# A change to a kernel

A Trainium2 kernel in raw Bass. Each change is traced through the code before it is run; then its result is given, and at the end why.

## The inputs

From the reference program:

~~~python
kernel_name = 'mk_xattn_seq_d4_seqx_r8_bd4a74'
~~~

The reference program's inputs, by name, type and shape:

~~~text
x: float32 [4, 256, 128]
ctx_1024: float32 [4, 256, 128]
mask_Bx1x1xS2_if1: int32 [4, 1, 1, 256]
mask_1x1xSxS2_ik0: int32 [1, 1, 256, 256]
mask_BxS2_ik0: int32 [4, 256]
L0_xattn_Wq1: float32 [16, 128, 8]
L0_xattn_Wk1: float32 [16, 128, 8]
L0_xattn_Wv1: float32 [16, 128, 8]
L0_xattn_Wq2: float32 [16, 128, 8]
L0_xattn_Wk2: float32 [16, 128, 8]
L0_xattn_Wv2: float32 [16, 128, 8]
L0_xattn_ln1_g: float32 [128]
L0_xattn_ln1_b: float32 [128]
L0_xattn_ln2_g: float32 [128]
L0_xattn_ln2_b: float32 [128]
L0_xattn_ln3_g: float32 [128]
L0_xattn_ln3_b: float32 [128]
L0_xattn_fc1_w: float32 [128, 128]
L0_xattn_fc1_b: float32 [128]
L0_xattn_fc2_w: float32 [128, 128]
L0_xattn_fc2_b: float32 [128]
L1_xattn_ln_g: float32 [128]
L1_xattn_ln_b: float32 [128]
L1_xattn_wq: float32 [128, 1024]
L1_xattn_bq: float32 [1024]
L1_xattn_wkv: float32 [128, 2048]
L1_xattn_bkv: float32 [2048]
L1_xattn_wo: float32 [1024, 128]
L1_xattn_bo: float32 [128]
L2_xattn_Wq1: float32 [128, 128]
L2_xattn_bq1: float32 [128]
L2_xattn_Wk1: float32 [128, 128]
L2_xattn_bk1: float32 [128]
L2_xattn_Wv1: float32 [128, 128]
L2_xattn_bv1: float32 [128]
L2_xattn_Wo1: float32 [128, 128]
L2_xattn_bo1: float32 [128]
L2_xattn_Wq2: float32 [128, 128]
L2_xattn_bq2: float32 [128]
L2_xattn_Wk2: float32 [128, 128]
L2_xattn_bk2: float32 [128]
L2_xattn_Wv2: float32 [128, 128]
L2_xattn_bv2: float32 [128]
L2_xattn_Wo2: float32 [128, 128]
L2_xattn_bo2: float32 [128]
L2_xattn_Wf1: float32 [512, 128]
L2_xattn_bf1: float32 [512]
L2_xattn_Wf2: float32 [128, 512]
L2_xattn_bf2: float32 [128]
L2_xattn_g1: float32 [128]
L2_xattn_be1: float32 [128]
L2_xattn_g2: float32 [128]
L2_xattn_be2: float32 [128]
L2_xattn_g3: float32 [128]
L2_xattn_be3: float32 [128]
L3_xattn_edge_fea: float32 [1]
L3_xattn_wq: float32 [128, 128]
L3_xattn_bq: float32 [128]
L3_xattn_wk: float32 [128, 128]
L3_xattn_bk: float32 [128]
L3_xattn_wv: float32 [128, 128]
L3_xattn_bv: float32 [128]
L3_xattn_gamma: float32 [128]
L3_xattn_beta: float32 [128]
~~~

## The kernel

This version passes the check below. Parts that the changes do not touch are left out, as marked.

~~~python
from contextlib import ExitStack
import numpy as np
import concourse.bass as bass
from concourse import mybir
F32 = mybir.dt.float32
BF16 = mybir.dt.bfloat16
I32 = mybir.dt.int32
ALU = mybir.AluOpType
ACT = mybir.ActivationFunctionType
AX = mybir.AxisListType
P = 128
B, S, D, H = 4, 256, 128, 16
DK = D // H
HS = 64
T = S // P
EPS = 1e-5
NEG = -(2.0 ** 126)
CAP = 2.0 ** 125
PAD = float(-2 ** 32 + 1)
PARTS = 3
# ... lines 21 to 24 left out
RING = 3
L0S, L0C, L1, L2S, L2C, L3 = range(6)
LAYERS = [L0S, L0C, L1, L2S, L2C, L3]
STEPS = [(layer, b) for layer in LAYERS for b in range(B)]
N = len(STEPS)
CAUSAL = (L0S, L1)
UNITS = 8
WEIGHTS = [("L0.q1", 128), ("L0.k1", 128), ("L0.v1", 128), ("L0.q2", 128), ("L0.k2", 128), ("L0.v2", 128),
           ("L0.fc1", 128), ("L0.fc2", 128), ("L1.q", 1024), ("L1.k", 1024), ("L1.v", 1024), ("L1.o", 1024),
           ("L2.q1", 128), ("L2.k1", 128), ("L2.v1", 128), ("L2.o1", 128),
           ("L2.q2", 128), ("L2.k2", 128), ("L2.v2", 128), ("L2.o2", 128), ("L2.f1", 512), ("L2.f2", 512),
# ... lines 36 to 46 stand in the diff
    for name, n in table:
        found[name] = (at, at + n)
# ... lines 49 to 61 left out
R_AT, R_N = offsets(ROWS)
# ... lines 63 to 67 left out
def narrow(n):
    return 0 <= n < N and STEPS[n][0] != L1
def wide(n):
    return 0 <= n < N and STEPS[n][0] == L1
# ... lines 72 to 110 stand in the diff
            if narrow(k + 1):
                plan.append(("s", k + 1, u))
            plan += pieces_at(k, u)
            if 0 <= k < N:
# ... lines 115 to 121 stand in the diff
def score_banks(n, v):
    g, t = divmod(v, T)
    if STEPS[n][0] in CAUSAL and t == 0:
        return [(t, 4 * g, 4, P)]
# ... lines 126 to 136 stand in the diff
    with ExitStack() as stack:
# ... lines 138 to 141 left out
        def sem(name):
            return stack.enter_context(nc.semaphore(name))
        w_sb = sb("w_sb", [P, RESIDENT + P])
        row_sb = sb("row_sb", [P, R_N])
# ... lines 146 to 153 left out
        v_sb = [sb(f"v_sb{b}", [P, T, H, 32]) for b in range(B)]
# ... lines 155 to 161 left out
        negmax = [sb(f"negmax{i}", [P, T, H]) for i in range(2)]
        nm_rest = sb("nm_rest", [P, T, 8])
        nm_parts = [sb(f"nm_parts{i}", [P, T, PARTS, 8], BF16) for i in range(2)]
        nm_rows = [sb(f"nm_rows{i}", [PARTS * 8, S], BF16) for i in range(2)]
        nm1 = sb("nm1", [P, T, 2])
        nm1_rest = sb("nm1_rest", [P, T, 2])
# ... lines 168 to 173 left out
        src_rows = sb("src_rows", [H, B, S], BF16)
        zero_row = sb("zero_row", [H, S], BF16)
        pad_row = sb("pad_row", [H, S], BF16)
        tgt_bias = sb("tgt_bias", [P, T, S], BF16)
        tgt_bias_t = sb("tgt_bias_t", [P, T, S], BF16)
        raw = [t[:, :, :].rearrange("p t n -> p (t n)") for t in v1_sb]
        int_tgt = raw[0][:, 0:4 * S].bitcast(I32).rearrange("p (w t k) -> p w t k", w=2, t=T)
        int_src = raw[0][0:H, 4 * S:8 * S].bitcast(I32).rearrange("p (b k) -> p b k", b=B)
        int_key = raw[1][:, 0:S].bitcast(I32)
        key_f = raw[1][:, S:2 * S]
        const_f = raw[1][:, 2 * S:2 * S + K_N - K_F32]
        key_min = sb("key_min", [P, 1])
        q_gate = sb("q_gate", [P, 1])
        q_gate_bias = sb("q_gate_bias", [P, 1])
        o_sb = sb("o_sb", [P, 4, S])
        res = [[sb(f"res{b}_{i}", [P, T, D]) for i in range(2)] for b in range(B)]
        ctx_sb = [sb(f"ctx_sb{b}", [P, T, D]) for b in range(B)]
        x_turned = [sb(f"x_turned{b}", [P, S]) for b in range(B)]
        ctx_turned = [sb(f"ctx_turned{b}", [P, S]) for b in range(B)]
        ctxm_turned = [sb(f"ctxm_turned{b}", [P, S]) for b in range(B)]
        kvn_turned = [sb(f"kvn_turned{b}", [P, S]) for b in range(B)]
        z_sb = sb("z_sb", [P, T, D])
        z_turned = sb("z_turned", [P, S])
        y_sb = sb("y_sb", [P, T, D])
        xh_sb = sb("xh_sb", [P, T, D])
        kvn_sb = sb("kvn_sb", [P, T, D])
# ... lines 200 to 203 left out
        mean_var = sb("mean_var", [P, T, 2])
        var_eps = sb("var_eps", [P, T])
        rstd = sb("rstd", [P, T])
        minus_half = sb("minus_half", [P, T])
        absmax = sb("absmax", [P, T])
        live0 = [sb(f"live0_{b}", [P, T]) for b in range(B)]
        live1 = [sb(f"live1_{b}", [P, T]) for b in range(B)]
# ... lines 211 to 213 left out
        m_ps = psum("m_ps", [P, 512])
        m_bf = m_ps[:, :].bitcast(BF16)
        small_loaded = sem("small_loaded")
        rows_loaded = sem("rows_loaded")
        ctx_t_loaded = sem("ctx_t_loaded")
# ... lines 219 to 224 stand in the diff
        dve_step = sem("dve_step")
        pool_step = sem("pool_step")
        stack_blank = [sem(f"stack_blank{i}") for i in range(RING)]
        v_blank = sem("v_blank")
        blank = sem("blank")
        consts_ready = sem("consts_ready")
        masks_ready = sem("masks_ready")
        work_full = sem("work_full")
        work_free = sem("work_free")
        s_full = sem("s_full")
        s_free = sem("s_free")
        st_full = sem("st_full")
        exp_done = sem("exp_done")
        pv_done = sem("pv_done")
# ... lines 239 to 242 left out
        stacked = [sem(f"stacked{i}") for i in range(RING)]
        key_row_ready = sem("key_row_ready")
        nm_parts_ready = sem("nm_parts_ready")
        nm_stacked = [sem(f"nm_stacked{i}") for i in range(2)]
        nm1_parts_ready = sem("nm1_parts_ready")
        x_ready = sem("x_ready")
        kv_ready = sem("kv_ready")
        y_ready = sem("y_ready")
        var_ready = sem("var_ready")
        rstd_ready = sem("rstd_ready")
        result_ready = sem("result_ready")
        stored = sem("stored")
        bounce = [nc.dram_tensor(f"bounce{i}", [2, PARTS, P, S], BF16, kind="Internal").ap() for i in range(2)]
# ... lines 256 to 258 left out
        def R(name, a=0, n=None):
            lo, hi = R_AT[name]
            return row_sb[:, lo + a:(hi if n is None else lo + a + n)]
        def R2(name):
            return R(name).unsqueeze(1).to_broadcast([P, T, D])
        def C(name, i=0):
            lo = C_AT[name][0] + i
            return col_sb[:, lo:lo + 1]
# ... lines 267 to 269 left out
            return const_bf[:, K_AT[name][0] - K_BF:K_AT[name][1] - K_BF]
        def by_head(ap, heads):
            return ap.unsqueeze(1).to_broadcast([ap.shape[0], heads, ap.shape[1]])
# ... lines 273 to 282 stand in the diff
            sp.dma_start(x_turned[0][:, :], x_t[:, 0:S]).then_inc(x0_loaded, 16)
            sp.dma_start(w_sb[:, W_CUTS[0]:W_CUTS[1]], weights[:, W_CUTS[0]:W_CUTS[1]]).then_inc(w_loaded[0], 16)
            sp.dma_start(const_sb[:, :], consts[:, 0:K_F32]).then_inc(small_loaded, 16)
            sp.dma_start(const_f, consts[:, K_F32:K_N]).then_inc(small_loaded, 16)
            sp.dma_start(col_sb[:, :], cols).then_inc(small_loaded, 16)
            def blank_stack(i):
                for t in (q_stack[i], k_stack[i]):
                    rows_ = t[PARTS * PARTS * DK:ALL_ROWS, :, :].rearrange("p h q -> p (h q)").bitcast(F32)
                    sp.dma_start(rows_, fixed_rows).then_inc(stack_blank[i], 16)
            blank_stack(0)
            for b in range(1, B):
# ... lines 294 to 314 stand in the diff
                    sp.wait_ge(pv_done, UNITS * NARROW[j - RING] + UNITS)
                sp.wait_ge(bounced[j % 2], 16 * (j // 2 + 1))
                src = bounce[j % 2]
                for a in range(PARTS):
                    part = src[0, a].rearrange("(d h) q -> d (h q)", h=H)
                    sp.dma_start(q_stack[slot][24 * a:24 * a + 24, :, :].rearrange("p h q -> p (h q)"),
                                 part.unsqueeze(0).to_broadcast([PARTS, DK, H * S])).then_inc(stacked[slot], 16)
                every = src[1].rearrange("a (d h) q -> (a d) (h q)", h=H)
                sp.dma_start(k_stack[slot][0:72, :, :].rearrange("p h q -> p (h q)"),
                             every.unsqueeze(0).to_broadcast([PARTS, PARTS * DK, H * S])).then_inc(stacked[slot], 16)
                sp.dma_start(k_stack[slot][MASK_ROW:MASK_ROW + 1, :, :], row).then_inc(stacked[slot], 16)
            blank_stack(1)
            blank_stack(2)
            def late_weights(x):
                for name in LATE[x]:
# ... lines 330 to 336 stand in the diff
                        late_weights("first")
                    elif n == step_of(L2S, 0):
                        sp.wait_ge(work_full, WORK[("v", 2 * B - 1, 0)] + 1)
# ... lines 340 to 353 left out
        def _(pool):
            steps = [0]
            def then(ins):
                steps[0] += 1
                ins.then_inc(pool_step, 1)
                pool.wait_ge(pool_step, steps[0])
# ... lines 360 to 365 left out
            then(nc.gpsimd.memset(ones[:, :], 1.0))
# ... lines 367 to 393 stand in the diff
                return nc.tensor.matmul(o, lhs, rhs, start=start, stop=True, skip_group_check=True)
# ... lines 395 to 397 left out
            def bias(o, rhs):
# ... lines 399 to 401 left out
            def scores(n, v):
# ... lines 403 to 405 left out
                if v == 0:
# ... lines 407 to 413 stand in the diff
                    if i >= 2:
                        pe.wait_ge(s_free, i - 1)
# ... lines 416 to 521 left out
            def piece(kind, n, u):
# ... lines 523 to 574 left out
                if kind == "out":
# ... lines 576 to 585 left out
                    for t in range(T):
                        last = mm(m_ps[:, t * P:(t + 1) * P], z_turned[:, t * P:(t + 1) * P],
                                  W("L2.o1" if layer == L2S else "L2.o2"), t == 0)
                    return last
                if kind == "x_turn":
                    pe.wait_ge(x_ready, X_TURNS[n])
                    r = res[b][x_buffer(layer)]
                    for t in range(T):
                        last = turn(m_ps[:, t * P:(t + 1) * P], r[:, t, :])
                    if layer == L0S:
                        for t in range(T):
# ... lines 597 to 603 stand in the diff
                if kind == "ff1":
# ... lines 605 to 624 left out
                if kind.startswith("v1_"):
                    t, half = divmod(int(kind[-1]), 2)
# ... lines 627 to 629 left out
                raise ValueError(kind)
# ... lines 631 to 636 stand in the diff
                    times_v(n, u)
# ... lines 638 to 648 left out
        def _(act):
            def full(kind, n, u=0):
                act.wait_ge(work_full, WORK[(kind, n, u)] + 1)
            def biased(o, i, c):
                return nc.scalar.activation(o, i, ACT.Identity, bias=c, scale=1.0)
            act.wait_ge(small_loaded, 48)
            for kind, n, u in PLAN:
# ... lines 656 to 675 left out
                elif kind == "qk":
# ... lines 677 to 684 left out
                    if layer in (L0S, L0C):
                        both = m_ps[:, :].rearrange("p (w q) -> p w q", w=2)
                        nc.scalar.activation(first, both, ACT.Copy)
                        nc.scalar.activation(q[:, :, :], both, ACT.Copy).then_inc(work_free, 1)
# ... lines 689 to 695 stand in the diff
                                                     bias=q_gate_bias[:, :], scale=q_gate[:, :])
                            else:
                                biased(o[:, 0, :], m_ps[:, 0:S], C(bq))
                            ins = biased(o[:, 1, :], m_ps[:, S:2 * S], C(bk))
# ... lines 700 to 711 left out
                elif kind == "qk1":
# ... lines 713 to 718 left out
                    for e in range(2):
                        half = slice(HS * e, HS * e + HS)
                        lo = C_AT["L1.bq"][0] + u
# ... lines 722 to 730 stand in the diff
                        nc.scalar.activation(ctxm_turned[b][:, :], m_ps[:, S:2 * S], ACT.Copy)
                    nc.scalar.activation(x_turned[b][:, :], m_ps[:, 0:S], ACT.Copy).then_inc(work_free, 1)
# ... lines 733 to 746 left out
        def _(dve):
            steps = [0]
            def then(ins):
                steps[0] += 1
                ins.then_inc(dve_step, 1)
                dve.wait_ge(dve_step, steps[0])
            def full(kind, n, u=0):
                dve.wait_ge(work_full, WORK[(kind, n, u)] + 1)
            v = nc.vector
# ... lines 756 to 791 stand in the diff
                if sem_of is None:
                    then(ins)
                else:
                    ins.then_inc(sem_of, 1)
# ... lines 796 to 827 stand in the diff
                        i = SBANK[("s1", n, u, x)]
# ... lines 829 to 835 left out
                        dve.wait_ge(blank, 1)
# ... lines 837 to 843 stand in the diff
                    then(v.reciprocal(rec1[:, :], o_ps[:, S:2 * S]))
# ... lines 845 to 854 stand in the diff
                        v.tensor_scalar(q0_own[:, :], K("own_head"), q[:, 0, 0:1], None, ALU.mult).then_inc(q0_ready, 1)
# ... lines 856 to 858 left out
                elif kind == "count":
# ... lines 860 to 864 left out
                    dve.wait_ge(work_free, after_use(kind, n))
                    then(v.tensor_reduce(length[:, :], nonzero[:, :], AX.X, ALU.add))
# ... lines 867 to 887 stand in the diff
                    if kind == "v1_0" and b >= 2:
                        dve.wait_ge(pv_done, UNITS * (n - 2) + UNITS)
                    v.tensor_tensor(v1_sb[b % 2][:, t, half * 512:half * 512 + 512], m_ps[:, :],
                                    R("L1.bv", half * 512, 512), ALU.add).then_inc(work_free, 1)
                elif kind in ("turn0", "turn1"):
# ... lines 893 to 896 left out
                    if t == 0 and layer in (L2S, L2C) and Z_TURNS[n] > 1:
                        last = [m for m in Z_TURNS if m < n][-1]
# ... lines 899 to 978 stand in the diff
    c[:, slice(*K_AT["ident"])] = np.eye(P)
# ... lines 980 to 993 left out
def kernel(**inputs):
# ... lines 995 to 1003 left out
    def l2(name):
        return a[f"L2_xattn_{name}"]
    def l3(name):
        return a[f"L3_xattn_{name}"]
# ... lines 1008 to 1011 left out
    for i in "12":
# ... lines 1013 to 1016 left out
        w[f"L2.k{i}"] = by_depth(l2(f"Wk{i}").T)
# ... lines 1018 to 1025 stand in the diff
        r[f"L2.g{i}"], r[f"L2.be{i}"] = l2(f"g{i}"), l2(f"be{i}")
    def depth_col(v):
        return v.reshape(H, DK).T.reshape(P, 1)
# ... lines 1029 to 1035 stand in the diff
        "weights": np.concatenate([w[name] for name, _ in WEIGHTS], axis=1),
        "rows": np.concatenate([r[name] for name, _ in ROWS]).reshape(1, R_N),
# ... lines 1038 to 1050 left out
~~~

## The check

Each version is built for the chip and then run in the instruction-level simulator with its race detector on. The run must end, and the outputs must be finite and agree with the reference within bounds. A version can fail by a data race, a semaphore race, a deadlock, NaN or inf, wrong values, a read of memory that it has not written, or a refusal by the build. The simulator fills memory that was never written with NaN and refuses most reads of bytes that still belong to an earlier tile.

## Change 1, to the kernel above

~~~diff
--- before.py
+++ after.py
@@ -36,11 +36,10 @@
            ("L3.q", 128), ("L3.k", 128), ("L3.v", 128)]
 ROWS = [("L0.g1", 128), ("L0.b1", 128), ("L0.g2", 128), ("L0.b2", 128), ("L0.g3", 128), ("L0.b3", 128),
         ("L0.fc2b", 128), ("L1.g", 128), ("L1.b", 128), ("L1.bv", 1024), ("L1.bo", 128),
-        ("L2.bv1", 128), ("L2.bo1", 128), ("L2.g1", 128), ("L2.be1", 128),
-        ("L2.bv2", 128), ("L2.bo2", 128), ("L2.g2", 128), ("L2.be2", 128),
+        ("L2.bo1", 128), ("L2.g1", 128), ("L2.be1", 128), ("L2.bo2", 128), ("L2.g2", 128), ("L2.be2", 128),
         ("L2.bf2", 128), ("L2.g3", 128), ("L2.be3", 128), ("L3.bv", 128), ("L3.g", 128), ("L3.b", 128)]
 COLS = [("L0.fc1b", 1), ("L1.bq", 8), ("L1.bk", 8), ("L2.bq1", 1), ("L2.bk1", 1), ("L2.bq2", 1), ("L2.bk2", 1),
-        ("L2.bf1", 4), ("L3.bq", 1), ("L3.bk", 1)]
+        ("L2.bf1", 4), ("L2.bv1", 1), ("L2.bv2", 1), ("L3.bq", 1), ("L3.bk", 1)]
 CONSTS = [("own_head", 16), ("key", 256), ("ident", 128), ("causal", 128), ("causalT", 128), ("pick", 256)]
 def offsets(table):
     at, found = 0, {}
@@ -72,39 +71,49 @@
 NARROW = [n for n in range(N) if narrow(n)]
 ORD = {n: j for j, n in enumerate(NARROW)}
 TAILS = {
-    L0S: [("turn0", 0), ("turn1", 0.5), ("x_turn", 4), ("kv_turn", 6)],
-    L0C: [("turn0", 0), ("turn1", 0.5), ("x_turn", 3), ("ff1", 4), ("ff2", 5), ("y_turn", 9)],
+    L0S: [("turn0", 0), ("turn1", 1.5), ("sum", 2), ("norm", 3), ("live", 4.5), ("x_turn", 6)],
+    L0C: [("turn0", 0), ("turn1", 1.5), ("sum", 2), ("norm", 3), ("x_turn", 4), ("ff1", 5.5), ("ff2", 6.5),
+          ("norm2", 7.5), ("again", 8.5), ("norm3", 9.5), ("y_turn", 10)],
     L1: [("out", 0), ("x_turn", 1)],
-    L2S: [("turn0", 0), ("turn1", 0.5), ("z_turn", 1.5), ("out", 2.5), ("x_turn", 5)],
-    L2C: [("turn0", 0), ("turn1", 0.5), ("z_turn", 1.5), ("out", 2.5), ("x_turn", 5), ("ff1a", 5.5), ("ff1b", 6),
-          ("ff2", 7), ("y_turn", 9)],
-    L3: [("turn0", 0), ("turn1", 0.5)],
+    L2S: [("turn0", 0), ("turn1", 1.5), ("z_turn", 2), ("out", 3), ("norm", 4), ("x_turn", 5.5)],
+    L2C: [("turn0", 0), ("turn1", 1.5), ("z_turn", 2), ("out", 3), ("norm", 4), ("x_turn", 5.5),
+          ("ff1a", 6), ("ff1b", 6.5), ("ff2", 7.5), ("norm2", 8.5), ("y_turn", 9.5)],
+    L3: [("turn0", 0), ("turn1", 1.5), ("sum", 2), ("norm", 3)],
 }
-BEFORE_WIDE = [("turn0", 0), ("turn1", 0.5), ("x_turn", 2), ("ff1", 3), ("ff2", 4), ("y_turn", 5)]
+BEFORE_WIDE = [("turn0", 0), ("turn1", 1), ("sum", 2), ("norm", 2.5), ("x_turn", 3), ("ff1", 3.5), ("ff2", 4),
+               ("norm2", 4.5), ("again", 5), ("norm3", 5.5), ("y_turn", 6)]
+NO_BANK = ("st", "pv", "s", "s1", "sum", "norm", "live", "norm2", "again", "norm3", "split", "kv_sum", "kv_norm",
+           "masks")
 def pieces_at(k, at):
     got = []
+    for n, half, p in ((k, 1, 1), (k + 1, 0, 5)):
+        if narrow(n) and p == at:
+            got.append(("nm", n, half))
     for n, place in ((k - 2, at + UNITS), (k - 1, at)):
         if 0 <= n < N:
             tail = BEFORE_WIDE if STEPS[n] == (L0C, B - 1) else TAILS[STEPS[n][0]]
             got += [(name, n, 0) for name, p in tail if p == place]
     if narrow(k + 2):
         counted = STEPS[k + 2][0] in (L0S, L0C)
-        got += [(name, k + 2, 0) for name, p in (("qk", 2), ("count", 3), ("v", 3.5))
+        got += [(name, k + 2, 0) for name, p in (("qk", 2.5), ("split", 3.5), ("count", 4.5), ("v", 5.5))
                 if p == at and (name != "count" or counted)]
+    if wide(k + 2):
+        places = (3.5, 4.5, 5.5) if narrow(k) else (6.5, 7, 7.5)
+        got += [(name, k + 2, 0) for name, p in zip(("kv_sum", "kv_norm", "kv_turn"), places) if p == at]
     if wide(k + 1):
         got += [(f"v1_{i}", k + 1, 0) for i, p in enumerate((1, 3, 5, 7)) if p == at]
-    for n, half, p in ((k + 1, 0, 5), (k, 1, 1)):
-        if narrow(n) and p == at:
-            got.append(("nm", n, half))
+    if k == B - 1 and at in MASKS_AT:
+        got.append(("masks", k, MASKS_AT.index(at)))
     return got
+MASKS_AT = (0.5, 5.5, 6.5, 7.5)
 def make_plan():
     plan = []
     for k in range(-2, N + 2):
         for u in range(UNITS):
             i = UNITS * k + u
-            for name, ahead in (("qk1", 3), ("s1", 2)):
+            for name, ahead in (("s1", 2), ("qk1", 3)):
                 n, p = divmod(i + ahead, UNITS)
-                if i >= 0 and wide(n):
+                if wide(n):
                     plan.append((name, n, p))
             if 0 <= i + 1 < UNITS * N:
                 plan.append(("st", *divmod(i + 1, UNITS)))
@@ -115,7 +124,7 @@
                 plan.append(("pv", k, u))
             plan += pieces_at(k, u + 0.5)
             n, p = divmod(i + 2, UNITS)
-            if i >= 0 and wide(n):
+            if wide(n):
                 plan.append(("nm1", n, p))
     return plan
 PLAN = make_plan()
@@ -126,11 +135,15 @@
     return [(t, 4 * g + 2 * x, 2, S) for x in range(2)]
 def number(events):
     return {e: i for i, e in enumerate(events)}
-WORK = number([e for e in PLAN if e[0] not in ("st", "pv", "s", "s1")])
+WORK = number([e for e in PLAN if e[0] not in NO_BANK])
 SBANK = number([(kind, n, v, x) for kind, n, v in PLAN if kind in ("s", "s1")
                 for x in range(len(score_banks(n, v)) if kind == "s" else 2)])
 def after_use(kind, n, u=0):
     return WORK[(kind, n, u)] + 1
+NORMS = number([e for e in PLAN if e[0] in ("sum", "again", "kv_sum", "ff2") or e[0] == "out" and narrow(e[1])])
+ADDED = {("y_turn", L0C): (1, "L1.bo"), ("x_turn", L1): (0, "L2.bo1"), ("x_turn", L2S): (1, "L2.bo2"),
+         ("x_turn", L2C): (0, "L2.bf2"), ("y_turn", L2C): (1, "L3.bv")}
+ADDS = number([(kind, STEPS[n]) for kind, n, _ in PLAN if 0 <= n < N and (kind, STEPS[n][0]) in ADDED])
 OUSE = number([(n, h) for n in range(N) for h in range(UNITS if wide(n) else 2)])
 def attention_stack_program(nc, x, x_t, ctx, ctx_t, weights, rows, cols, consts, fixed_rows, src_mask, tgt_mask, tgt_mask_t,
                             key_mask, out):
@@ -219,6 +232,8 @@
         x0_loaded = sem("x0_loaded")
         x_loaded = sem("x_loaded")
         tok_loaded = sem("tok_loaded")
+        ctx_loaded = sem("ctx_loaded")
+        bias_added = sem("bias_added")
         w_loaded = [sem(f"w_loaded{i}") for i in range(len(W_CUTS) - 1)]
         late_loaded = {x: sem(f"late_loaded_{x}") for x in LATE}
         masks_loaded = sem("masks_loaded")
@@ -273,10 +288,16 @@
         def has(name):
             return {n: i + 1 for i, n in enumerate(n for n in range(N) if (name, n, 0) in WORK)}
         X_TURNS, Y_TURNS, Z_TURNS = has("x_turn"), has("y_turn"), has("z_turn")
-        KV_TURNS, COUNTS = has("kv_turn"), has("count")
+        COUNTS = has("count")
         def step_of(layer, b):
             return STEPS.index((layer, b))
         STARTS_IN = {L0S: 0, L0C: 1, L1: 1, L2S: 0, L2C: 1, L3: 1}
+        def split(engine, then_, src, rest_, p):
+            then_(engine.tensor_scalar(src, src, CAP, None, ALU.min))
+            then_(engine.tensor_copy(p(0), src))
+            then_(engine.tensor_tensor(rest_, src, p(0), ALU.subtract))
+            then_(engine.tensor_copy(p(1), rest_))
+            return engine.tensor_tensor(p(2), rest_, p(1), ALU.subtract)
         block = stack.enter_context(nc.Block())
         @block.sync
         def _(sp):
@@ -294,21 +315,22 @@
                 sp.dma_start(x_turned[b][:, :], x_t[:, b * S:(b + 1) * S]).then_inc(x_loaded, 16)
             for b in range(B):
                 sp.dma_start(res[b][0][:, :, :], x[b].rearrange("(t p) d -> p t d", p=P)).then_inc(tok_loaded, 16)
-                sp.dma_start(ctx_sb[b][:, :, :], ctx[b].rearrange("(t p) d -> p t d", p=P)).then_inc(tok_loaded, 16)
-            def stack_step(n):
-                j, layer, b = ORD[n], *STEPS[n]
-                slot = j % RING
+            def store_parts(n):
+                j = ORD[n]
                 sp.wait_ge(parts_ready, j + 1)
                 if j >= 2:
                     sp.wait_ge(stacked[(j - 2) % RING], 16 * 5 * ((j - 2) // RING + 1))
                 sp.dma_start(bounce[j % 2].rearrange("w a p q -> p (w a) q"),
                              parts[j % 2][:, :, :, :].rearrange("p w a q -> p (w a) q")).then_inc(bounced[j % 2], 16)
+            def stack_step(n):
+                j, layer, b = ORD[n], *STEPS[n]
+                slot = j % RING
                 if layer in (L0S, L0C):
                     sp.wait_ge(key_row_ready, COUNTS[n])
                     row = key_row[b][:, :]
                 else:
                     if j == ORD[step_of(L2S, 0)]:
-                        sp.wait_ge(masks_ready, 1)
+                        sp.wait_ge(masks_ready, len(MASKS_AT))
                     row = {L2S: zero_row[:, :], L2C: src_rows[:, b, :], L3: pad_row[:, :]}[layer]
                 sp.wait_ge(stack_blank[slot], 32)
                 if j >= RING:
@@ -330,7 +352,9 @@
                     lo, hi = W_AT[name]
                     sp.dma_start(W(name), weights[:, lo:hi]).then_inc(late_loaded[x], 16)
             for kind, n, half in PLAN:
-                if kind == "v" and narrow(n):
+                if kind == "split":
+                    store_parts(n)
+                elif kind == "v":
                     stack_step(n)
                     if n == B:
                         sp.wait_ge(work_full, WORK[("v", B - 1, 0)] + 1)
@@ -367,27 +391,43 @@
             then(nc.gpsimd.memset(nm1_parts[:, :, :], 0.0))
             nc.gpsimd.memset(minus_half[:, :], -0.5).then_inc(blank, 1)
             pool.wait_ge(blank, 1)
+            for b in range(B):
+                pool.dma_start(ctx_sb[b][:, :, :], ctx[b].rearrange("(t p) d -> p t d", p=P)).then_inc(ctx_loaded, 16)
+            pool.wait_ge(stacked[0], 16 * 5)
+            pool.dma_start(row_sb[:, :], rows.to_broadcast([P, R_N])).then_inc(rows_loaded, 16)
             for i in range(1, len(W_CUTS) - 1):
                 a, z = W_CUTS[i], W_CUTS[i + 1]
                 pool.dma_start(w_sb[:, a:z], weights[:, a:z]).then_inc(w_loaded[i], 16)
-            pool.dma_start(row_sb[:, :], rows.to_broadcast([P, R_N])).then_inc(rows_loaded, 16)
-            for b in range(B):
-                pool.dma_start(ctx_turned[b][:, :], ctx_t[:, b * S:(b + 1) * S]).then_inc(ctx_t_loaded, 16)
-            pool.dma_start(int_src[:, :, :], src_mask.to_broadcast([H, B * S])).then_inc(masks_loaded, 16)
-            pool.dma_start(int_tgt[:, 0, :, :], tgt_mask.rearrange("(t p) k -> p t k", p=P)).then_inc(masks_loaded, 16)
-            pool.dma_start(int_tgt[:, 1, :, :], tgt_mask_t.rearrange("(t p) k -> p t k", p=P)).then_inc(masks_loaded, 16)
-            for d in range(DK):
-                pool.dma_start(int_key[H * d:H * d + H, :],
-                               key_mask.unsqueeze(1).to_broadcast([B, H // B, S])).then_inc(masks_loaded, 16)
-            norms = [0]
-            def inverse_root():
-                norms[0] += 1
-                pool.wait_ge(var_ready, norms[0])
-                then(nc.gpsimd.tensor_scalar(var_eps[:, :], mean_var[:, :, 1], EPS, None, ALU.add))
-                nc.gpsimd.tensor_tensor(rstd[:, :], var_eps[:, :], minus_half[:, :], ALU.pow).then_inc(rstd_ready, 1)
-            for kind, n, _ in PLAN:
-                for _ in range(norms_after(kind, n)):
-                    inverse_root()
+            def other_loads():
+                pool.dma_start(int_src[:, :, :], src_mask.to_broadcast([H, B * S])).then_inc(masks_loaded, 16)
+                for i, m in enumerate((tgt_mask, tgt_mask_t)):
+                    pool.dma_start(int_tgt[:, i, :, :], m.rearrange("(t p) k -> p t k", p=P)).then_inc(masks_loaded, 16)
+                for d in range(DK):
+                    pool.dma_start(int_key[H * d:H * d + H, :],
+                                   key_mask.unsqueeze(1).to_broadcast([B, H // B, S])).then_inc(masks_loaded, 16)
+                for b in range(B):
+                    pool.dma_start(ctx_turned[b][:, :], ctx_t[:, b * S:(b + 1) * S]).then_inc(ctx_t_loaded, 16)
+            for kind, n, u in PLAN:
+                layer, b = STEPS[n] if 0 <= n < N else (None, None)
+                if kind == "s" and u % 4 == 3:
+                    j, half = ORD[n], u // 4
+                    pool.wait_ge(s_free, SBANK[("s", n, u, len(score_banks(n, u)) - 1)] + 1)
+                    if j:
+                        pool.wait_ge(work_full, after_use("nm", NARROW[j - 1], half))
+                    p = nm_parts[half]
+                    split(nc.gpsimd, then, negmax[j % 2][:, :, 8 * half:8 * half + 8], nm_rest[:, :, :],
+                          lambda a: p[:, :, a, :]).then_inc(nm_parts_ready, 1)
+                if (kind, n, u) in NORMS:
+                    pool.wait_ge(var_ready, NORMS[(kind, n, u)] + 1)
+                    then(nc.gpsimd.tensor_scalar(var_eps[:, :], mean_var[:, :, 1], EPS, None, ALU.add))
+                    nc.gpsimd.tensor_tensor(rstd[:, :], var_eps[:, :], minus_half[:, :], ALU.pow).then_inc(rstd_ready, 1)
+                if (kind, layer) in ADDED:
+                    buffer, bias = ADDED[(kind, layer)]
+                    pool.wait_ge(work_full, after_use(kind, n))
+                    nc.gpsimd.tensor_tensor(res[b][buffer][:, :, :], res[b][buffer][:, :, :], R2(bias),
+                                            ALU.add).then_inc(bias_added, 1)
+                if (kind, n) == ("s", 1) and u == 0:
+                    other_loads()
         @block.tensor
         def _(pe):
             def mm(o, lhs, rhs, start):
@@ -407,7 +447,7 @@
                     pe.wait_ge(stacked[j % RING], 16 * 5 * (j // RING + 1))
                     pe.wait_ge(stack_blank[j % RING], 32)
                     if n == step_of(L2S, 0):
-                        pe.wait_ge(masks_ready, 1)
+                        pe.wait_ge(masks_ready, len(MASKS_AT))
                 for x, (t, h0, heads, keys) in enumerate(score_banks(n, v)):
                     i = SBANK[("s", n, v, x)]
                     ps = s_ps[i % 2]
@@ -597,7 +637,7 @@
                             last = turn(m_ps[:, S + t * P:S + (t + 1) * P], ctxm_sb[:, t, :])
                     return last
                 if kind == "kv_turn":
-                    pe.wait_ge(kv_ready, KV_TURNS[n])
+                    pe.wait_ge(kv_ready, b + 1)
                     for t in range(T):
                         last = turn(m_ps[:, t * P:(t + 1) * P], kvn_sb[:, t, :])
                     return last
@@ -631,6 +671,8 @@
             pe.wait_ge(small_loaded, 48)
             pe.wait_ge(consts_ready, 2)
             for kind, n, u in PLAN:
+                if kind in NO_BANK and kind not in ("st", "pv", "s", "s1"):
+                    continue
                 if kind == "st":
                     scores_t(n, u)
                 elif kind == "pv":
@@ -689,7 +731,7 @@
                     else:
                         bq, bk = {L2S: ("L2.bq1", "L2.bk1"), L2C: ("L2.bq2", "L2.bk2"), L3: ("L3.bq", "L3.bk")}[layer]
                         if layer == L3 and b == 0:
-                            act.wait_ge(masks_ready, 1)
+                            act.wait_ge(masks_ready, len(MASKS_AT))
                         for o in (first, q):
                             if layer == L3:
                                 nc.scalar.activation(o[:, 0, :], m_ps[:, 0:S], ACT.Identity,
@@ -722,9 +764,19 @@
                         nc.scalar.activation(q1_sb[pair % 3][half, e, :], m_ps[half, 0:S], ACT.Identity,
                                              bias=col_sb[half, lo:lo + 1], scale=1.0)
                     biased(k1_sb[pair % 3][:, :], m_ps[:, S:2 * S], C("L1.bk", u)).then_inc(work_free, 1)
+                elif kind == "v":
+                    full(kind, n)
+                    if n >= B:
+                        act.wait_ge(pv_done, UNITS * (n - B) + UNITS)
+                    else:
+                        act.wait_ge(v_blank, b + 1)
+                    for t in range(T):
+                        ins = nc.scalar.activation(v_sb[b][:, t, :, 0:DK],
+                                                   m_ps[:, t * P:(t + 1) * P].rearrange("p (h d) -> p h d", d=DK), ACT.Copy)
+                    ins.then_inc(work_free, 1)
                 elif kind == "z_turn":
                     full(kind, n)
-                    nc.scalar.activation(z_turned[:, :], m_ps[:, 0:S], ACT.Copy).then_inc(work_free, 1)
+                    biased(z_turned[:, :], m_ps[:, 0:S], C("L2.bv1" if layer == L2S else "L2.bv2")).then_inc(work_free, 1)
                 elif kind == "x_turn":
                     full(kind, n)
                     if layer == L0S:
@@ -756,36 +808,35 @@
             dve.wait_ge(small_loaded, 48)
             v.tensor_copy(const_bf[:, 0:P], K("ident")).then_inc(consts_ready, 1)
             v.tensor_copy(const_bf[:, P:K_N - K_BF], const_f).then_inc(consts_ready, 1)
-            dve.wait_ge(tok_loaded, 16 * 2 * B)
-            for b in range(B):
-                then(v.tensor_reduce(absmax[:, :], res[b][0][:, :, :], AX.X, ALU.max, apply_absolute_value=True))
-                then(v.tensor_scalar(live0[b][:, :], absmax[:, :], 0.0, None, ALU.not_equal))
-            def masks():
-                dve.wait_ge(masks_loaded, 16 * (3 + DK))
-                then(v.tensor_scalar(src_rows[:, :, :], int_src[:, :, :], 0.0, NEG, ALU.is_equal, ALU.mult))
-                then(v.tensor_scalar(tgt_bias[:, :, :], int_tgt[:, 0, :, :], 0.0, NEG, ALU.is_equal, ALU.mult))
-                then(v.tensor_scalar(tgt_bias_t[:, :, :], int_tgt[:, 1, :, :], 0.0, NEG, ALU.is_equal, ALU.mult))
-                then(v.tensor_copy(key_f[:, :], int_key[:, :]))
-                then(v.tensor_reduce(key_min[:, :], key_f[:, :], AX.X, ALU.min))
-                then(v.tensor_scalar(q_gate[:, :], key_min[:, :], 0.0, None, ALU.is_equal))
-                then(v.tensor_tensor(q_gate_bias[:, :], q_gate[:, :], C("L3.bq"), ALU.mult))
-                v.tensor_scalar(pad_row[:, :], key_f[0:H, :], key_min[0:H, :], PAD * DK ** 0.5, ALU.subtract,
-                                ALU.mult).then_inc(masks_ready, 1)
-            norms = [0]
-            def layer_norm(o, y, g, beta, sem_of=None):
+            def masks(part):
+                if part == 0:
+                    dve.wait_ge(masks_loaded, 16 * (3 + DK))
+                    v.tensor_scalar(src_rows[:, :, :], int_src[:, :, :], 0.0, NEG, ALU.is_equal,
+                                    ALU.mult).then_inc(masks_ready, 1)
+                elif part <= 2:
+                    v.tensor_scalar((tgt_bias, tgt_bias_t)[part - 1][:, :, :], int_tgt[:, part - 1, :, :], 0.0, NEG,
+                                    ALU.is_equal, ALU.mult).then_inc(masks_ready, 1)
+                else:
+                    then(v.tensor_copy(key_f[:, :], int_key[:, :]))
+                    then(v.tensor_reduce(key_min[:, :], key_f[:, :], AX.X, ALU.min))
+                    then(v.tensor_scalar(q_gate[:, :], key_min[:, :], 0.0, None, ALU.is_equal))
+                    then(v.tensor_tensor(q_gate_bias[:, :], q_gate[:, :], C("L3.bq"), ALU.mult))
+                    v.tensor_scalar(pad_row[:, :], key_f[0:H, :], key_min[0:H, :], PAD * DK ** 0.5, ALU.subtract,
+                                    ALU.mult).then_inc(masks_ready, 1)
+            def moments(y):
                 for t in range(T):
                     ins = v.bn_stats(stats[:, t, :], y[:, t, :])
                 then(ins)
                 for t in range(T):
                     ins = v.bn_aggr(mean_var[:, t, :], stats[:, t, :])
                 ins.then_inc(var_ready, 1)
-                norms[0] += 1
-                dve.wait_ge(var_ready, norms[0])
+            def normalise(o, y, g, beta, summed, sem_of=None):
+                dve.wait_ge(var_ready, NORMS[summed] + 1)
                 for t in range(T):
                     ins = v.scalar_tensor_tensor(out=xh_sb[:, t, :], in0=y[:, t, :], scalar=mean_var[:, t, 0:1],
                                                  in1=R(g), op0=ALU.subtract, op1=ALU.mult)
                 then(ins)
-                dve.wait_ge(rstd_ready, norms[0])
+                dve.wait_ge(rstd_ready, NORMS[summed] + 1)
                 for t in range(T):
                     ins = v.scalar_tensor_tensor(out=o[:, t, :], in0=xh_sb[:, t, :], scalar=rstd[:, t:t + 1],
                                                  in1=R(beta), op0=ALU.mult, op1=ALU.add)
@@ -796,32 +847,19 @@
             def row_mask(live, r):
                 then(v.tensor_reduce(absmax[:, :], r[:, :, :], AX.X, ALU.max, apply_absolute_value=True))
                 then(v.tensor_scalar(live[:, :], absmax[:, :], 0.0, None, ALU.not_equal))
-            def split(src, rest_, p):
-                then(v.tensor_scalar(src, src, CAP, None, ALU.min))
-                then(v.tensor_copy(p(0), src))
-                then(v.tensor_tensor(rest_, src, p(0), ALU.subtract))
-                then(v.tensor_copy(p(1), rest_))
-                return v.tensor_tensor(p(2), rest_, p(1), ALU.subtract)
             for kind, n, u in PLAN:
                 layer, b = STEPS[n]
                 old = res[b][STARTS_IN[layer]]
                 if kind == "s":
                     j = ORD[n]
+                    if j >= 2 and u % 4 == 0:
+                        dve.wait_ge(nm_parts_ready, 2 * (j - 2) + u // 4 + 1)
                     for x, (t, h0, heads, keys) in enumerate(score_banks(n, u)):
                         i = SBANK[("s", n, u, x)]
                         dve.wait_ge(s_full, i + 1)
                         v.tensor_reduce(negmax[j % 2][:, t, h0:h0 + heads],
                                         s_ps[i % 2][:, 0:heads * keys].rearrange("p (h k) -> p h k", h=heads),
                                         AX.X, ALU.max, negate=True).then_inc(s_free, 1)
-                        last_bank = i + 1
-                    if u % 4 == 3:
-                        half = u // 4
-                        dve.wait_ge(s_free, last_bank)
-                        if j:
-                            dve.wait_ge(work_full, WORK[("nm", NARROW[j - 1], half)] + 1)
-                        p = nm_parts[half]
-                        split(negmax[j % 2][:, :, 8 * half:8 * half + 8], nm_rest[:, :, :],
-                              lambda a: p[:, :, a, :]).then_inc(nm_parts_ready, 1)
                 elif kind == "s1":
                     pair = UNITS * b + u
                     for x, t in enumerate((1, 0)):
@@ -837,7 +875,7 @@
                     if pair:
                         pn, pu = divmod(UNITS * n + u - 1, UNITS)
                         dve.wait_ge(work_full, WORK[("nm1", pn, pu)] + 1)
-                    split(nm1[:, :, :], nm1_rest[:, :, :],
+                    split(v, then, nm1[:, :, :], nm1_rest[:, :, :],
                           lambda a: nm1_parts[:, :, 2 * a:2 * a + 2]).then_inc(nm1_parts_ready, 1)
                 elif kind == "pv" and wide(n):
                     dve.wait_ge(pv_done, UNITS * n + u + 1)
@@ -845,10 +883,10 @@
                     if u == 0 and b:
                         dve.wait_ge(work_full, WORK[("out", n - 1, 0)] + 1)
                     v.tensor_tensor(ctx1_t[:, u, :], o_ps[:, 0:S], rec1[:, :], ALU.mult).then_inc(o_free, 1)
-                elif kind == "qk":
+                elif kind == "split":
                     j = ORD[n]
                     q, p = qk_sb[j % 2], parts[j % 2]
-                    dve.wait_ge(work_free, after_use(kind, n))
+                    dve.wait_ge(work_free, after_use("qk", n))
                     if layer in (L0S, L0C):
                         if COUNTS[n] > 1:
                             dve.wait_ge(work_full, WORK[("count", n - 1, 0)] + 1)
@@ -867,21 +905,10 @@
                     lo, hi = K_AT["key"]
                     v.tensor_scalar(key_row[b][:, :], const_sb[0:H, lo:hi], length[:, :], NEG, ALU.is_ge,
                                     ALU.mult).then_inc(key_row_ready, 1)
-                elif kind == "v":
-                    full(kind, n)
-                    if n >= B:
-                        dve.wait_ge(pv_done, UNITS * (n - B) + UNITS)
-                    else:
-                        dve.wait_ge(v_blank, b + 1)
-                    o = v_sb[b][:, :, :, 0:DK]
-                    i = m_ps[:, 0:S].rearrange("p (t h d) -> p t h d", t=T, d=DK)
-                    bv = {L2S: "L2.bv1", L2C: "L2.bv2", L3: "L3.bv"}.get(layer)
-                    for t in range(T):
-                        if bv is None:
-                            ins = v.tensor_copy(o[:, t], i[:, t])
-                        else:
-                            ins = v.tensor_tensor(o[:, t], i[:, t], R(bv).rearrange("p (h d) -> p h d", d=DK), ALU.add)
-                    ins.then_inc(work_free, 1)
+                    if layer == L0S:
+                        if b == 0:
+                            dve.wait_ge(tok_loaded, 16 * B)
+                        row_mask(live0[b], res[b][0])
                 elif kind.startswith("v1_"):
                     t, half = divmod(int(kind[-1]), 2)
                     full(kind, n)
@@ -899,80 +926,91 @@
                         dve.wait_ge(work_full, WORK[("z_turn", last, 0)] + 1)
                     v.tensor_tensor(z_sb[:, t, :].rearrange("p (h d) -> p h d", d=DK), heads[:, :, 0:DK],
                                     rec[:, :].unsqueeze(2).to_broadcast([P, H, DK]), ALU.mult).then_inc(work_free, 1)
-                    if t == 0:
-                        continue
-                    dve.wait_ge(work_free, after_use(kind, n))
+                elif kind == "sum":
+                    dve.wait_ge(work_free, after_use("turn1", n))
+                    if layer == L3:
+                        dve.wait_ge(bias_added, ADDS[("y_turn", (L2C, b))] + 1)
+                        then(v.tensor_tensor(y_sb[:, :, :], z_sb[:, :, :], old[:, :, :], ALU.add))
+                    else:
+                        live = live0[b] if layer == L0S else live1[b]
+                        for t in range(T):
+                            ins = v.scalar_tensor_tensor(out=y_sb[:, t, :], in0=z_sb[:, t, :], scalar=live[:, t:t + 1],
+                                                         in1=old[:, t, :], op0=ALU.mult, op1=ALU.add)
+                        then(ins)
+                    moments(y_sb)
+                elif kind == "norm":
                     if n == 0:
                         dve.wait_ge(rows_loaded, 16)
-                    if layer in (L2S, L2C):
-                        continue
-                    if layer == L3:
-                        then(v.tensor_tensor(y_sb[:, :, :], z_sb[:, :, :], old[:, :, :], ALU.add))
-                        layer_norm(res[b][0][:, :, :], y_sb, "L3.g", "L3.b", result_ready)
-                        continue
-                    live = live0[b] if layer == L0S else live1[b]
-                    for t in range(T):
-                        ins = v.scalar_tensor_tensor(out=y_sb[:, t, :], in0=z_sb[:, t, :], scalar=live[:, t:t + 1],
-                                                     in1=old[:, t, :], op0=ALU.mult, op1=ALU.add)
-                    then(ins)
-                    if layer == L0C:
-                        layer_norm(res[b][0][:, :, :], y_sb, "L0.g2", "L0.b2", x_ready)
-                        continue
-                    layer_norm(res[b][1][:, :, :], y_sb, "L0.g1", "L0.b1")
+                    if layer == L0S:
+                        normalise(res[b][1], y_sb, "L0.g1", "L0.b1", ("sum", n, 0))
+                    elif layer == L0C:
+                        normalise(res[b][0], y_sb, "L0.g2", "L0.b2", ("sum", n, 0), x_ready)
+                    elif layer == L2S:
+                        normalise(res[b][1], y_sb, "L2.g1", "L2.be1", ("out", n, 0), x_ready)
+                    elif layer == L2C:
+                        normalise(res[b][0], y_sb, "L2.g2", "L2.be2", ("out", n, 0), x_ready)
+                    else:
+                        normalise(res[b][0], y_sb, "L3.g", "L3.b", ("sum", n, 0), result_ready)
+                elif kind == "live":
                     row_mask(live1[b], res[b][1])
-                    if b:
+                    if b == 0:
+                        dve.wait_ge(ctx_loaded, 16 * B)
+                    else:
                         dve.wait_ge(work_full, WORK[("x_turn", n - 1, 0)] + 1)
                     for t in range(T):
                         ins = v.tensor_scalar(ctxm_sb[:, t, :], ctx_sb[b][:, t, :], live1[b][:, t:t + 1], None, ALU.mult)
                     ins.then_inc(x_ready, 1)
-                    if b:
-                        dve.wait_ge(work_full, WORK[("kv_turn", n - 1, 0)] + 1)
-                    layer_norm(kvn_sb[:, :, :], ctx_sb[b], "L1.g", "L1.b", kv_ready)
+                elif kind == "kv_sum":
+                    moments(ctx_sb[b])
+                elif kind == "kv_norm":
+                    dve.wait_ge(work_full, kvn_last_read(kind, n))
+                    normalise(kvn_sb, ctx_sb[b], "L1.g", "L1.b", ("kv_sum", n, 0), kv_ready)
                 elif kind == "out":
                     full(kind, n)
-                    bo = {L1: "L1.bo", L2S: "L2.bo1", L2C: "L2.bo2"}[layer]
-                    v.tensor_tensor(y_sb[:, :, :], m_ps[:, 0:S].rearrange("p (t d) -> p t d", t=T), old[:, :, :],
+                    added = {L1: ("y_turn", (L0C, b)), L2S: ("x_turn", (L1, b)), L2C: ("x_turn", (L2S, b))}[layer]
+                    dve.wait_ge(bias_added, ADDS[added] + 1)
+                    summed = res[b][0] if layer == L1 else y_sb
+                    v.tensor_tensor(summed[:, :, :], m_ps[:, 0:S].rearrange("p (t d) -> p t d", t=T), old[:, :, :],
                                     ALU.add).then_inc(work_free, 1)
-                    dve.wait_ge(work_free, after_use(kind, n))
-                    if layer == L1:
-                        v.tensor_tensor(res[b][0][:, :, :], y_sb[:, :, :], R2(bo), ALU.add).then_inc(x_ready, 1)
-                    else:
-                        then(v.tensor_tensor(y_sb[:, :, :], y_sb[:, :, :], R2(bo), ALU.add))
-                        g, be = ("L2.g1", "L2.be1") if layer == L2S else ("L2.g2", "L2.be2")
-                        layer_norm(res[b][x_buffer(layer)][:, :, :], y_sb, g, be, x_ready)
+                    if layer != L1:
+                        dve.wait_ge(work_free, after_use(kind, n))
+                        moments(y_sb)
                 elif kind == "ff2":
                     full(kind, n)
-                    bf, g, be = ("L0.fc2b", "L0.g3", "L0.b3") if layer == L0C else ("L2.bf2", "L2.g3", "L2.be3")
-                    x2 = res[b][0]
-                    v.tensor_tensor(z_sb[:, :, :], m_ps[:, 0:S].rearrange("p (t d) -> p t d", t=T), R2(bf),
-                                    ALU.add).then_inc(work_free, 1)
-                    dve.wait_ge(work_free, after_use(kind, n))
                     if layer == L0C:
+                        v.tensor_tensor(xh_sb[:, :, :], m_ps[:, 0:S].rearrange("p (t d) -> p t d", t=T), R2("L0.fc2b"),
+                                        ALU.add).then_inc(work_free, 1)
+                        dve.wait_ge(work_free, after_use(kind, n))
                         for t in range(T):
-                            ins = v.scalar_tensor_tensor(out=y_sb[:, t, :], in0=z_sb[:, t, :],
-                                                         scalar=live0[b][:, t:t + 1], in1=x2[:, t, :],
+                            ins = v.scalar_tensor_tensor(out=y_sb[:, t, :], in0=xh_sb[:, t, :],
+                                                         scalar=live0[b][:, t:t + 1], in1=res[b][0][:, t, :],
                                                          op0=ALU.mult, op1=ALU.add)
                         then(ins)
-                        layer_norm(res[b][1][:, :, :], y_sb, g, be)
-                        last = ("y_turn", n - 1, 0) if b else ("kv_turn", step_of(L0S, B - 1), 0)
-                        dve.wait_ge(work_full, WORK[last] + 1)
-                        layer_norm(kvn_sb[:, :, :], res[b][1], "L1.g", "L1.b", y_ready)
                     else:
-                        then(v.tensor_tensor(y_sb[:, :, :], z_sb[:, :, :], x2[:, :, :], ALU.add))
-                        layer_norm(res[b][1][:, :, :], y_sb, g, be, y_ready)
-                elif kind == "x_turn" and n == step_of(L0C, 0):
-                    masks()
+                        dve.wait_ge(bias_added, ADDS[("x_turn", (L2C, b))] + 1)
+                        v.tensor_tensor(y_sb[:, :, :], m_ps[:, 0:S].rearrange("p (t d) -> p t d", t=T), res[b][0][:, :, :],
+                                        ALU.add).then_inc(work_free, 1)
+                        dve.wait_ge(work_free, after_use(kind, n))
+                    moments(y_sb)
+                elif kind == "norm2":
+                    if layer == L0C:
+                        normalise(res[b][1], y_sb, "L0.g3", "L0.b3", ("ff2", n, 0))
+                    else:
+                        normalise(res[b][1], y_sb, "L2.g3", "L2.be3", ("ff2", n, 0), y_ready)
+                elif kind == "again":
+                    moments(res[b][1])
+                elif kind == "norm3":
+                    last = kvn_last_read(kind, n)
+                    if last:
+                        dve.wait_ge(work_full, last)
+                    normalise(kvn_sb, res[b][1], "L1.g", "L1.b", ("again", n, 0), y_ready)
+                elif kind == "masks":
+                    masks(u)
+def kvn_last_read(kind, n):
+    reads = [e for e in PLAN[:PLAN.index((kind, n, 0))] if e[0] == "kv_turn" or e[0] == "y_turn" and STEPS[e[1]][0] == L0C]
+    return WORK[reads[-1]] + 1 if reads else 0
 def x_buffer(layer):
     return {L0S: 1, L0C: 0, L1: 0, L2S: 1, L2C: 0}[layer]
-def norms_after(kind, n):
-    layer = STEPS[n][0]
-    if kind == "turn1":
-        return {L0S: 2, L0C: 1, L2S: 0, L2C: 0, L3: 1}[layer]
-    if kind == "out":
-        return {L1: 0, L2S: 1, L2C: 1}[layer]
-    if kind == "ff2":
-        return {L0C: 2, L2C: 1}[layer]
-    return 0
 def shape_constants():
     c = np.zeros((P, K_N), np.float32)
     i = np.arange(P)
@@ -1018,8 +1056,7 @@
         w[f"L2.v{i}"] = l2(f"Wv{i}").T
         w[f"L2.o{i}"] = l2(f"Wo{i}").T
     r = {"L0.fc2b": l0("fc2_b"), "L1.g": a["L1_xattn_ln_g"], "L1.b": a["L1_xattn_ln_b"],
-         "L1.bv": a["L1_xattn_bkv"][H * HS:], "L1.bo": a["L1_xattn_bo"], "L2.bv1": l2("bv1"), "L2.bo1": l2("bo1"),
-         "L2.bv2": l2("bv2"), "L2.bo2": l2("bo2"), "L2.bf2": l2("bf2"), "L3.bv": l3("bv"), "L3.g": l3("gamma"),
+         "L1.bv": a["L1_xattn_bkv"][H * HS:], "L1.bo": a["L1_xattn_bo"], "L2.bo1": l2("bo1"), "L2.bo2": l2("bo2"), "L2.bf2": l2("bf2"), "L3.bv": l3("bv"), "L3.g": l3("gamma"),
          "L3.b": l3("beta")}
     for i in "123":
         r[f"L0.g{i}"], r[f"L0.b{i}"] = l0(f"ln{i}_g"), l0(f"ln{i}_b")
@@ -1029,7 +1066,8 @@
     c = {"L0.fc1b": l0("fc1_b").reshape(P, 1), "L1.bq": a["L1_xattn_bq"].reshape(UNITS, P).T,
          "L1.bk": a["L1_xattn_bkv"][:H * HS].reshape(UNITS, P).T, "L2.bq1": depth_col(l2("bq1")),
          "L2.bk1": depth_col(l2("bk1")), "L2.bq2": depth_col(l2("bq2")), "L2.bk2": depth_col(l2("bk2")),
-         "L2.bf1": l2("bf1").reshape(4, P).T, "L3.bq": depth_col(l3("bq")), "L3.bk": depth_col(l3("bk"))}
+         "L2.bf1": l2("bf1").reshape(4, P).T,
+         "L2.bv1": l2("bv1").reshape(P, 1), "L2.bv2": l2("bv2").reshape(P, 1), "L3.bq": depth_col(l3("bq")), "L3.bk": depth_col(l3("bk"))}
     tgt = a["mask_1x1xSxS2_ik0"].reshape(S, S)
     arrays = {
         "x": a["x"], "x_t": a["x"].reshape(B * S, D).T, "ctx": a["ctx_1024"], "ctx_t": a["ctx_1024"].reshape(B * S, D).T,
~~~

### Trace

1. Hunks in order.
- ROWS drops L2.bv1, L2.bv2; COLS gains them.
- TAILS, BEFORE_WIDE and `pieces_at` are re-timed. New kinds are sum, norm, live, norm2, again, norm3, split, kv_sum, kv_norm and masks; kv_turn moves to `wide(k + 2)`.
- `make_plan` swaps s1 and qk1.
- WORK excludes NO_BANK; NORMS, ADDED and ADDS are new tables.
- Semaphores `ctx_loaded`, `bias_added` are added; KV_TURNS is removed.
- SP is split into `store_parts` and `stack_step`; `masks_ready` now counts to 4.
- Pool: reordered loads, the nm split, the norms and the bias adds into `res`.
- PE: NO_BANK kinds skipped, `kv_ready` target `b + 1`.
- ACT takes over "v", and z_turn gains a bias.
- DVE: layer_norm becomes `moments` plus `normalise`, and the tails are rewritten.
- Host arrays follow the tables.

2. Pool start-up. Can `pool.wait_ge(stacked[0], 16 * 5)` block what it needs? Step 0's slot gets three q DMAs, one k and one row, so 5*16 = 80. SP issues them at `v` of n=0, after `store_parts(0)` at place 3.5 (DVE split) and count at 4.5. Slot 0 is next used at j=3, behind `pv_done`, so only j=0's increments meet 80. Rows load after that and are first used at `norm` of n=0 behind `rows_loaded`. Which weights W_CUTS[0:1] holds is in left-out lines. The wait itself is satisfiable provided qk and v of step 0 need only the SP-loaded cut.

3. Token and context loads. `tok_loaded` now receives only four res DMAs, and the wait is `16 * B` = 64, the whole total. `ctx_loaded` receives four DMAs and is waited at 64 in `live` of b=0, before `ctx_sb` is read. kv_sum for n=8 comes at k=6, later on the same engine. Both totals are full counts, which is what the Trainium skill's DMA page requires.

4. Pool nm split. For s(n,3) and s(n,7), Pool waits `s_free` up to the last bank of that unit, then for j>0 the previous step's `nm` of the same half. nm(n-1,0) is planned at k=n-2, place 5, and nm(n-1,1) at k=n-1, place 1; s(n,3) and s(n,7) stand at k=n-1, u=3 and u=7. Both are earlier in the plan. DVE's reuse of `negmax[j%2]` waits `2 * (j - 2) + u // 4 + 1`: j=2 gives 1 then 2, matching Pool's half-by-half increments. Operands are SBUF only, as GpSimd must have.

5. Norm state. `moments` writes `mean_var` and Pool writes `rstd`; could two sums overlap before their normalise? In L0S: sum 2, norm 3. In L0C: sum 2, norm 3, ff2 6.5, norm2 7.5, again 8.5, norm3 9.5. Those last two fall at 0.5 and 1.5 of the next step, before its sum at 2. kv_sum at 3.5 and kv_norm at 4.5 sit after norm 3. For k=8 the tail is BEFORE_WIDE, with norm3 at 5.5, and kv_sum at 6.5. Every sum is consumed before the next. `normalise` waits `rstd_ready` at its own NORMS index, and Pool visits the same events in plan order.

6. kvn_sb. `kvn_last_read` gives the latest earlier kv_turn or L0C y_turn, which is waited through `work_full`. PE waits `kv_ready, b + 1`, and kv_norm increments once per L1 batch: 1 to 4. Consistent.

7. Biases. The L2 v bias moves behind a normalised attention; z_turned is feature by token, so a [P,1] column in natural order fits. ADDED buffers: L1 starts from 1 and gets L1.bo at y_turn; L2S from 0, bo1; L2C from 1, bo2; ff2 adds res[b][0] with bf2; L3 from 1, bv. Each reader waits `bias_added` at its ADDS index, and Pool adds only after the PE turn has completed.

8. Masks. Loads go out at s(1,0); the four parts run at k=3 and make `masks_ready` 4 = `len(MASKS_AT)`. The first v1 write over `raw` is at k=7. These close.

9. The L1 `out`, a rewritten block with removed lines. Before, its second op ended `R2(bo), ALU.add).then_inc(x_ready, 1)`. Now `summed = res[b][0] if layer == L1 else y_sb`, the add increments only `work_free`, and `if layer != L1:` guards `moments`. Who raises `x_ready` for L1? Printed increments are `live` (L0S), `norm` for L0C, L2S and L2C. L1 has neither live nor norm: its TAILS entry is `[("out", 0), ("x_turn", 1)]`.

10. Is the wait gone with it? PE still has `if kind == "x_turn": pe.wait_ge(x_ready, X_TURNS[n])`, unconditional, and no hunk edits it. `X_TURNS = has("x_turn")` numbers every step whose ("x_turn", n, 0) is in WORK; x_turn is not in NO_BANK, and L1 has one. So n=0 needs 1, n=7 needs 8, n=8 needs 9.

11. The counts by hand. L0S b=0..3: `live` raises to 4. L0C b=0..3: `norm` raises to 8, one each, since `sem_of` is applied once after the loop. L1 b=0, n=8: out runs at k=9, place 0, adds nothing to `x_ready`. x_turn at place 1 waits for 9 with the semaphore at 8.

12. Could a later increment supply the ninth? The next is `norm` of n=12 (L2S b=0), which needs the PE's turns, z_turn and out of that step, all later in PE program order than x_turn of n=8. PE stands, so DVE, ACT and Pool drain and stop. In the old code each of the five layers with an x_turn raised `x_ready` exactly once per step, so no hidden spare increment is needed to explain the count of 9. `work_free` would order the data, yet it does not raise `x_ready`.

13. Weighing. The first eight steps showed no unordered access in the printed lines; reordered tails, Pool split and bias adds all close. The missing L1 `x_ready` increment is certain on every schedule: PE waits for 9 at the x_turn of step 8 and the value stays 8. The forecast is a hang; a race seen earlier in the left-out lines is the remaining alternative.

Verdict before the run: it deadlocks (chance of passing: 3 in 100).

### Result

The version deadlocked.

~~~text
DeadlockException: Deadlock detected!
simulate(): machine quiescent with 15 timeline(s) still parked — deadlock:
  Core 0: DVE waits for PE, PE waits for DVE.
  Core 0: DVE is stuck at I-8541 (EventSemaphore, just before kernel.py:917): work_full (Sem125) is 112 and must be >= 114. PE I-3022 (Matmult, kernel.py:437) would add 1, but comes 1 instruction after I-3021, where PE is stuck; 167 more instructions would add to it.
  Core 0: PE is stuck at I-3021 (Matmult, kernel.py:437): x_ready (Sem145) is 8 and must be >= 9. DVE I-9111 (TensorScalarPtr, kernel.py:841) wo
~~~

## Trying a fix

Step 11 found it: PE at `x_turn` of n=8 waits `x_ready` for 9 against 8. DVE's 112 of 114 on `work_full` only follows PE. A repair must keep L1's turn behind `out`; `work_free` already marks that write, so counts after L1 fall by B.

~~~diff
--- before.py
+++ after.py
@@ -629,5 +629,8 @@
                     return last
                 if kind == "x_turn":
-                    pe.wait_ge(x_ready, X_TURNS[n])
+                    if layer == L1:
+                        pe.wait_ge(work_free, after_use("out", n))
+                    else:
+                        pe.wait_ge(x_ready, X_TURNS[n] - (B if n > step_of(L1, B - 1) else 0))
                     r = res[b][x_buffer(layer)]
                     for t in range(T):
~~~

The L1 `out` add writes `res[b][0]` and raises `work_free`, so PE's wait for `after_use("out", n)` covers exactly the data it turns. The `x_ready` targets become 1 to 8 for L0 and 9 to 16 for L2, matching the remaining increments. The new risk is an off-by-B count, which the arithmetic excludes. What the hang hid from L1 onward, including left-out uses of shared buffers, remains the larger risk; printed bias adds and norms close. Chance of passing: 85 in 100.

The patched version passed the check.

The run confirms that the `x_ready` counts close and that nothing hidden by the hang fails the check; it was not run on a chip. The patch cures the fault: PE waits for the add that writes `res[b][0]`, and no printed overlap or part of the change is given up. Another place is DVE's L1 `out`, with a further instruction raising `x_ready` after the add, as before.

## Why change 1 failed

A wait for a count needs every increment that its target numbers; another semaphore that orders the same data does not raise it. Before the change, the second add of the L1 `out` supplied that increment once per step, so the numbering over all `x_turn` steps held.

The rule comes from the code and the message. A chip would hang too: the Trainium skill's page on hangs lists unsatisfiable semaphore waits as a cause.

The trace in hindsight. The forecast was right, and steps 9 to 12 decided it. Step 2 depended on left-out lines for the weights of the first cut and said so; the run reached the `x_turn` of n=8, so Pool's early wait on `stacked[0]` did not block. The closings of steps 4 to 8 are supported by the patched version, which keeps those lines and passes with the race detector on.

To carry over. When a rewritten block drops a `then_inc`, list every wait on that semaphore and recompute the table of targets: unless another instruction takes over the increment, the wait that it served and the numbering of later steps must both change.
